# A change to a kernel

A Trainium2 kernel in raw Bass for eight cores. Each change is traced through the code before it is run; then its result is given, and at the end why.

## The inputs

The reference program's inputs, by name, type and shape, before any split over the cores:

~~~text
x: float32 [8, 128, 256]
ctx_2048: float32 [8, 128, 256]
mask_BxS2_bk0: bool [8, 128]
L0_xattn_W_qkv: float32 [768, 256]
L0_xattn_W_o: float32 [256, 256]
L0_xattn_beta_q: float32 []
L0_xattn_beta_k: float32 []
L0_xattn_gate: float32 []
L0_xattn_log_tau: float32 []
L0_ffn_gate_w: float32 [256, 8]
L0_ffn_w1: float32 [8, 256, 128]
L0_ffn_b1: float32 [8, 128]
L0_ffn_w2: float32 [8, 128, 256]
L0_ffn_b2: float32 [8, 256]
L0_ffn_shared_w1: float32 [256, 256]
L0_ffn_shared_b1: float32 [256]
L0_ffn_shared_w2: float32 [256, 256]
L0_ffn_shared_b2: float32 [256]
L1_xattn_Wq: float32 [256, 256]
L1_xattn_Wk: float32 [256, 256]
L1_xattn_Wv: float32 [256, 256]
L1_ffn_gate_w: float32 [8, 256]
L1_ffn_w1: float32 [8, 256, 176]
L1_ffn_w3: float32 [8, 256, 176]
L1_ffn_w2: float32 [8, 176, 256]
L1_ffn_sw1: float32 [256, 352]
L1_ffn_sw3: float32 [256, 352]
L1_ffn_sw2: float32 [352, 256]
L2_ffn_router_w: float32 [64, 256]
L2_ffn_gate_up_proj: float32 [64, 128, 256]
L2_ffn_down_proj: float32 [64, 256, 64]
L2_ffn_shared_gate_w: float32 [64, 256]
L2_ffn_shared_up_w: float32 [64, 256]
L2_ffn_shared_down_w: float32 [256, 64]
L2_ffn_shared_expert_gate_w: float32 [1, 256]
L3_xattn_Wh: float32 [2, 128, 128]
L3_xattn_wg_w: float32 [256, 256]
L3_xattn_wo_w: float32 [256, 256]
L3_xattn_gn_gamma: float32 [256]
L3_xattn_gn_beta: float32 [256]
L3_ffn_w_gate: float32 [256, 8]
L3_ffn_w_gate_up: float32 [8, 256, 256]
L3_ffn_w_down: float32 [8, 128, 256]
L3_ffn_w_sh_gate_up: float32 [256, 1024]
L3_ffn_w_sh_down: float32 [512, 256]
~~~

## The kernel

This version passes the check below. Parts that the changes do not touch are left out, as marked.

~~~python
from contextlib import ExitStack
import concourse.bass as bass
from concourse import mybir
F32 = mybir.dt.float32
F32R = mybir.dt.float32r
U8 = mybir.dt.uint8
ALU = mybir.AluOpType
ACT = mybir.ActivationFunctionType
AX = mybir.AxisListType
P = 128
D = 256
K = D // P
CORES = 8
B = 8
SQ = P // B
T = B * P
LN_EPS = 1e-5
RMS_EPS = 1e-6
GN_EPS = 1e-3
HEADS1 = 32
HD1 = D // HEADS1
G4 = 4 * HD1
GROUPS1 = D // G4
PAIR = 2 * SQ
STEP = 3 * SQ
HALF = HEADS1 // K
ROWS = P // 2
QUART = HALF // 2
TASKS = [(0, 1, True), (1, 1, True), (2, 1, True), (4, 1, False), (3, 1, True), (5, 1, False), (6, 2, False)]
# ... lines 30 to 36 stand in the diff
NEG = -3.0e38
class Ffn:
    def __init__(self, experts, unit, shared, gate_rows, top, up, act, widths, shared_last=False):
        self.experts, self.gate_rows, self.top, self.up, self.act = experts, gate_rows, top, up, act
        rows = [(unit, e) for e in range(experts)]
        rows = rows + [(shared, experts)] if shared_last else [(shared, None)] + rows
        edges = [sum(u for u, _ in rows[:i]) for i in range(len(rows) + 1)]
        self.groups, at = [], 0
        for width in widths:
            cut = [(max(a, at), min(b, at + width), e) for a, b, (_, e) in zip(edges, edges[1:], rows)]
            self.groups.append(Group(up, at, width, [(a - at, b - a, e) for a, b, e in cut if b > a]))
            at += width
        assert at == edges[-1]
class Group:
    def __init__(self, up, first, width, segments):
        self.up, self.first, self.width, self.segments = up, first, width, segments
        self.chunks = [(a, min(P, width - a)) for a in range(0, width, P)]
        self.down_at = up * K * width
        self.down_cols = len(self.chunks) * D
        self.cols = self.down_at + self.down_cols
FFN = [
    Ffn(8, 128, 256, 8, 2, 1, ACT.Gelu, [256, 512, 384, 128]),
    Ffn(8, 176, 352, 8, 2, 2, ACT.Silu, [352, 512, 512, 256, 128]),
    Ffn(64, 64, 64, 65, 8, 2, ACT.Silu, [512] * 7 + [384, 192], shared_last=True),
    Ffn(8, 128, 512, 8, 2, 2, ACT.Silu, [512, 512, 384, 128]),
]
GROUPS = [g for f in FFN for g in f.groups]
BASE = [sum(len(f.groups) for f in FFN[:n]) for n in range(len(FFN) + 1)]
MAXW = 512
DOWNW = max(g.down_cols for g in GROUPS)
SPLIT0 = BASE[1]
POOL_SPLIT = [BASE[1], BASE[1] + 1, BASE[1] + 2]
# ... lines 69 to 77 stand in the diff
_at = WHT_AT + K * P
for _f in FFN:
    GATE_AT.append(_at)
    _at += K * _f.gate_rows
REST_W = _at
F0_HIDDEN = sum(g.width for g in FFN[0].groups)
EARLY = 2 * K * D + 2 * K * D + F0_HIDDEN + 5 * B * HEADS1
RING, HIGHS = 12800, 8192
EARLY_AT = RING - EARLY
KF_AT = HIGHS - K * T - B * D
def places(sizes, room):
    spans, at = [], 0
    for n in sizes:
        at = 0 if at + n > room else at
        spans.append((at, at + n))
        at += n
    over = [max([j for j in range(i) if spans[j][0] < b and spans[j][1] > a], default=None) for i, (a, b) in enumerate(spans)]
    return spans, over
RING_SPANS, RING_OVER = places([g.down_at for g in GROUPS], RING)
HIGH_SPANS, HIGH_OVER = places([g.down_at for g in GROUPS[SPLIT0:]], HIGHS)
LATER_LOADS = sorted([(RING_OVER[g], 0, g) for g in range(11, len(GROUPS))] + [(g - DOWN_SLOTS + 2, 1, g) for g in range(8, len(GROUPS))])
SPLIT_BLOCKS = [2 * n + 1 for n in range(1, len(FFN))]
def program(nc, x_in, ident_in, coef_in, attn0_in, ctx_t, ctx_n, kv_in, rest_in, mask_in, b1_in, b2_in,
            gamma_in, beta_in, decay_in, headmask_in, w_in, out):
    with ExitStack() as ctx:
        def sb(name, shape, dt=F32):
            return ctx.enter_context(nc.sbuf_tensor(name, shape, dt))
        def sem(name):
# ... lines 106 to 120 left out
        kv_w = sb_early("kv_w", [P, K, 2 * D])
        kss, k_a, k_b, k_h, k_y = (sb_early(n, [P, B * HEADS1]) for n in ("kss", "k_a", "k_b", "k_h", "k_y"))
# ... lines 123 to 128 left out
        kf = turned_keys.enter_context(nc.sbuf_tensor("kf", [P, B, D], F32))
# ... lines 130 to 134 left out
        cn = sb("cn", [P, B, D + 1])
# ... lines 136 to 151 left out
        qd = sb("qd", [P, K, B * STEP])
        ed = sb("ed", [P, B * STEP])
# ... lines 154 to 156 left out
        with nc.sbuf_tensor("ksq", [P, B, D], F32) as ksq:
            pass
        v3 = sb("v3", [P, B, D])
# ... lines 160 to 162 left out
        vo = sb("vo", [P, B, GROUPS1, 2 * G4])
        qsq, qn = sb("qsq", [P, D]), sb("qn", [P, D])
        qss, q_y, q_a, q_b, q_h = (sb(n, [P, HEADS1]) for n in ("qss", "q_y", "q_a", "q_b", "q_h"))
        minus_means, wo_means = sb("minus_means", [P, B]), sb("wo_means", [P, K])
# ... lines 167 to 177 left out
        qx = phase1.enter_context(nc.sbuf_tensor("qx", [P, K, B // 2, QUART, 2 * SQ], F32))
# ... lines 179 to 187 left out
        ps = ctx.enter_context(nc.psum_tensor("ps", [P, 8, 512], F32))
# ... lines 189 to 208 left out
        v3_ps, v3_ready, diag_zero = sem("v3_ps"), sem("v3_ready"), sem("diag_zero")
# ... lines 210 to 214 left out
        kv_ps, kf_ready, vo_ready, ksq_ready = sem("kv_ps"), sem("kf_ready"), sem("vo_ready"), sem("ksq_ready")
        kt_ps, kt_ready = sem("kt_ps"), sem("kt_ready")
        vals_ps, sk_ready, mixed_out = sem("vals_ps"), sem("sk_ready"), [sem("mixed_out0"), sem("mixed_out1")]
# ... lines 218 to 247 left out
        def halves_of(g):
            n = GROUPS[g].down_at
            return (0, n // 2), (n // 2, n)
        def loaded(g):
            return up_loaded[g % UP_SEMS], 16 * (g // UP_SEMS + 1)
        def lows(g):
            return len([i for i in range(SPLIT0, g + 1) if i not in POOL_SPLIT])
        def pool_lows(g):
            return len([i for i in range(SPLIT0, g + 1) if i in POOL_SPLIT])
        def row_spans(group):
            full = sum(P for _, size in group.chunks if size == P)
            spans = [(group.width - full, slice(full, full + P))] if full < group.width else []
            return spans + ([(P, slice(0, full))] if full else [])
        def xt_count(block):
            return block + 1 if block < 4 else block
        def keys(b):
            return slice(b * P, (b + 1) * P)
        def batches(j):
            b, n, _ = TASKS[j]
            return slice(b, b + n)
        def tasks_for(first, end):
            return max(j for j, (b, n, _) in enumerate(TASKS) if b < end and b + n > first) + 1
        def with_values(j):
            return len([t for t in TASKS[:j + 1] if t[2]])
        def own(windows):
            if len(windows.shape) == 3:
                return windows.rearrange("p k (b t) -> p k b t", t=STEP)[:, :, :, 0:SQ]
            return windows.rearrange("p (b t) -> p b t", t=STEP)[:, :, 0:SQ]
# ... lines 276 to 281 stand in the diff
        def mixed(c, r):
            return (rr[:, c, r, :, :].rearrange("p h (b t) -> p h b t", t=SQ),
                    ps[:, 4 + 2 * c + r, :].rearrange("p (b h t) -> p h b t", b=B, h=4))
        LAST_UNIT = len(UNITS) - 1
        def unit_heads(u):
            return [slice(0, QUART), slice(QUART, HALF)] if u == LAST_UNIT else [slice(0, HALF)]
        def score_banks(u):
            return 2 * (u % 2)
        def mixes(c, r):
            return 4 * c + 4 + (r if c == K - 1 else 0)
        B1_BANKS = [(0, slice(1024, F0_HIDDEN)), (1, slice(0, 512)), (4, slice(512, 1024))]
        GATE_BANK, UP_BANK, HT_BANK, Y_BANK, X_BANK = 0, 2, 4, 6, 7
# ... lines 294 to 300 stand in the diff
            sp.dma_start(x[:, :], x_in).then_inc(ld_x, 16)
            sp.dma_start(ident[:, :], ident_in).then_inc(ld_ident, 16)
            sp.dma_start(attn0_w[:, 0, :, :].rearrange("p k d -> p (k d)"), attn0_in[:, 0:K * D]).then_inc(ld_a0, 16)
            for k in range(K):
                sp.dma_start(ct[:, k, :], ctx_t[k * P:(k + 1) * P, :]).then_inc(ld_ct[k], 16)
            for k in range(K):
                sp.dma_start(kv_w[:, k, :], kv_in[:, k * 2 * D:(k + 1) * 2 * D]).then_inc(ld_kv[k], 16)
            sp.dma_start(cn[:, :, 0:D], ctx_n.rearrange("b p d -> p b d")).then_inc(ld_cn, 16)
            sp.dma_start(attn0_w[:, 1, :, :].rearrange("p k d -> p (k d)"), attn0_in[:, K * D:2 * K * D]).then_inc(ld_wo, 16)
            sp.dma_start(rest_w[:, GATE_AT[0]:], rest_in[:, GATE_AT[0]:]).then_inc(ld_gates, 16)
            KV_AT = EARLY_AT + 2 * K * D + F0_HIDDEN
            def load_up(g):
                n, (a, b) = GROUPS[g].down_at, RING_SPANS[g]
                if RING_OVER[g] is not None:
                    sp.wait_ge(up_ps, RING_OVER[g] + 1)
                if b > EARLY_AT:
                    sp.wait_ge(y_ps, 1)
                if b > EARLY_AT + 2 * K * D:
                    sp.wait_ge(z_ready, SPLIT0)
                if b > KV_AT:
                    sp.wait_ge(vals_ps, 2)
                if b > KV_AT + 2 * K * D:
                    sp.wait_ge(sk_ready, 2 * len(UNITS) if b > RING - B * HEADS1 else 1)
                sp.dma_start(weights(g, 0, n), w_in[g][:, 0:n]).then_inc(loaded(g)[0], 16)
            def load_down(g):
                a, n, last = GROUPS[g].down_at, GROUPS[g].down_cols, g - DOWN_SLOTS
                if last >= 0:
                    sp.wait_ge(dn_ps, last + 1)
# ... lines 329 to 364 left out
        def _(pool):
# ... lines 366 to 377 left out
            pool.memset(vo[:, :, :, G4:2 * G4], 1.0).then_inc(const_ready, 1)
# ... lines 379 to 389 left out
            pool.wait_ge(kt_ps, B // 2)
# ... lines 391 to 399 left out
        def _(pe):
            def stay_busy(steps, bank=X_BANK):
                for _ in range(steps):
                    pe.matmul(ps[:, bank, 0:P], spare[:, :], spare[:, :], start=True, stop=True)
            def turn(block):
                stay_busy(WARM_TURN[block], bank=UP_BANK + 1 if block == 2 else X_BANK)
# ... lines 406 to 413 left out
                stay_busy(WARM_TURNED[block], bank=HT_BANK + 1 if block == 3 else UP_BANK + 1)
# ... lines 415 to 417 left out
            def project(dst, w, source):
                for k in range(K):
                    last = pe.matmul(dst, source(k), w(k), start=k == 0, stop=k == K - 1)
                return last
            def own_products(dst, weights, moving, steps, ready=()):
                for k in range(steps):
# ... lines 424 to 426 left out
                    for i in range(2):
                        for b in range(i, B, 2):
# ... lines 429 to 431 left out
            def own_keys(bank, ready=()):
                return own_products(lambda rows: ps[rows, bank, 0:P], lambda k, c: qd[:, k, c],
                                    lambda k, b: ct[:, k, keys(b)], K, ready)
            def own_context(bank, width):
                return own_products(lambda rows: ps[rows, bank, 0:width], lambda _, c: ed[:, c], lambda _, b: cn[:, b, 0:width], 1)
            def residual(block):
                if block:
                    pe.wait_ge(x_added, block)
                else:
                    pe.wait_ge(ld_x, 16)
                pe.matmul(ps[:, Y_BANK, 0:D], ident[:, :], x[:, :], start=True, stop=False)
            def centred_residual(block, width):
                pe.wait_ge(xn_ready, 2 * block + 2)
                pe.matmul(ps[:, Y_BANK, 0:width], ident[:, :], xn[:, 0:width], start=True, stop=False)
            def keys_values(j, steps=range(K)):
                b, n, values = TASKS[j]
                if j == 0:
                    pe.wait_ge(b1_ready, 1)
                if j == 1:
                    pe.wait_ge(b1_ready, 3)
                if TASK_BANKS[j] in TASK_BANKS[:j]:
                    before = max(i for i in range(j) if TASK_BANKS[i] == TASK_BANKS[j])
                    pe.wait_ge(vo_ready, with_values(before))
                width = 2 * D if values else D
                for i in range(n):
                    for k in steps:
                        if j == 0:
                            pe.wait_ge(ld_kv[k], 16)
                        last = pe.matmul(ps[:, TASK_BANKS[j], i * D:i * D + width], ct[:, k, keys(b + i)], kv_w[:, k, 0:width],
                                         start=k == 0, stop=k == K - 1)
                if K - 1 in steps:
                    last.then_inc(kv_ps, 1)
            def key_turns(w):
# ... lines 465 to 475 stand in the diff
                pe.wait_ge(ones_ready, 1)
                for halves, row in ((b1_hi, b1_h), (b1_lo, b1_l)):
                    for i, (bank, c) in enumerate(B1_BANKS):
                        pe.wait_ge(halves, i + 1)
                        last = pe.matmul(ps[:, bank, 0:c.stop - c.start], ones_r[:, :], row[:, c], start=row is b1_h, stop=row is b1_l)
                        if row is b1_l:
                            last.then_inc(b1_ps, 1)
            def attend0():
                pe.wait_ge(spare_ready, 1)
                stay_busy(WARM_START)
                pe.wait_ge(ld_ident, 16)
                turn(0)
                bias_rows()
                pe.wait_ge(ld_a0, 16)
                for e in range(K):
                    for k in range(K):
                        last = pe.matmul(ps[:, Q_BANKS[e], 0:P], attn0_w[:, 0, k, e * P:(e + 1) * P], tokens(0, k),
                                         start=k == 0, stop=k == K - 1)
                    last.then_inc(q_ps[e], 1)
                pe.wait_ge(ld_ct[0], 16)
                pe.wait_ge(qd_ready[0], 1)
                own_keys(3, ready=[(ld_ct[1], 16), (qd_ready[1], 1)]).then_inc(sc_ps, 1)
                for j in SORT_TASKS:
                    keys_values(j)
                pe.wait_ge(ep_ready, 1)
                pe.transpose(ps[:, 5, 0:P], ep[:, :], ident[:, :]).then_inc(ept_ps, 1)
                keys_values(GAP_TASK, steps=[0])
# ... lines 503 to 516 left out
            def up(g):
# ... lines 518 to 520 left out
                if g < SPLIT0:
                    pe.wait_ge(*loaded(g))
                    project(ps[:, UP_BANK + g % 2, 0:group.width],
# ... lines 524 to 528 left out
                    pe.wait_ge(wup_rest, pool_lows(g))
                else:
                    pe.wait_ge(wup_lo, lows(g))
                parts = [(k, xt_h, half) for k in range(K) for half in (highs, low_halves)] + [(k, xt_l, highs) for k in range(K)]
                for m in range(2):
                    dst = ps[:, (GATE_BANK, UP_BANK)[m] + g % 2, 0:group.width]
                    for p, (k, src, half) in enumerate(parts):
                        if g in BASE and m == 0 and src is xt_l:
                            pe.wait_ge(xl_ready, BASE.index(g))
                        a = (m * K + k) * group.width
                        last = pe.matmul(dst, src[:, k, :], half(g, a, a + group.width), start=p == 0, stop=p == len(parts) - 1)
                last.then_inc(up_ps, 1)
            def hidden_turn(g):
                pe.wait_ge(h_ready, g + 1)
                if g >= 2:
                    pe.wait_ge(ht_ready, g - 1)
                for a, size in GROUPS[g].chunks:
                    last = pe.transpose(ps[0:size, HT_BANK + g % 2, a:a + P], hid[:, g % 2, a:a + size], ident[:, :])
                last.then_inc(ht_ps, 1)
            def down(g, first, last_group):
                group, slot = GROUPS[g], g % DOWN_SLOTS
                pe.wait_ge(ht_ready, g + 1)
                pe.wait_ge(down_loaded[slot], 16 * (g // DOWN_SLOTS + 1))
                for c, (a, size) in enumerate(group.chunks):
                    last = pe.matmul(ps[:, Y_BANK, 0:D], ht[0:size, g % 2, a:a + P], down_ring[0:size, slot, c * D:(c + 1) * D],
                                     start=first and c == 0, stop=last_group and c == len(group.chunks) - 1)
                last.then_inc(dn_ps, 1)
            def experts(n):
# ... lines 557 to 563 stand in the diff
                turn(2 * n + 1)
                if n == 2:
                    centred_residual(5, D)
                if n == 0:
                    pe.wait_ge(ld_gates, 16)
                project(ps[:, HT_BANK + 1, 0:f.gate_rows], lambda k: router(n, k), lambda k: tokens(2 * n + 1, k)).then_inc(lg_ps, 1)
                if n:
                    pe.wait_ge(xh_ready, n)
                for i in range(count + 2):
                    if n == 1 and i == 1:
                        pe.wait_ge(v3_ready, 2)
                    if i < count:
                        up(g0 + i)
                    if 1 <= i <= count:
                        hidden_turn(g0 + i - 1)
                    if n == 0 and i < len(TASKS_AFTER):
                        for j in TASKS_AFTER[i]:
                            keys_values(j)
                    if n == 0 and i == 0:
                        pe.wait_ge(gate_ready, 1)
                        pe.transpose(ps[0:f.experts + 1, X_BANK, 0:P], gates[:, 0:f.experts + 1], ident[:, :]).then_inc(gt_ps, 1)
                    if n == 0 and i == 1:
                        pe.wait_ge(ld_b2, 16)
                        pe.wait_ge(gt_ready, 1)
                        pe.matmul(ps[:, Y_BANK, 0:D], gt[:, :], b2[:, :], start=False, stop=False)
                    if n == 0 and i < len(TURNS_AFTER):
                        for w in TURNS_AFTER[i]:
                            key_turns(w)
                    if i >= 2:
                        down(g0 + i - 2, n == 3 and i == 2, i == count + 1)
            def values3(b):
                for h in range(2):
                    at_ = (b % 2) * D + h * P
                    last = pe.matmul(ps[:, V3_BANKS[b // 2], at_:at_ + P], ct[:, h, keys(b)],
                                     rest_w[:, WH_AT + h * P:WH_AT + (h + 1) * P], start=True, stop=True)
# ... lines 599 to 626 stand in the diff
                            rows = slice(r * ROWS, (r + 1) * ROWS)
                            last = pe.matmul(ps[:, score_banks(u) + r, t * QUART * SQ:(t + 1) * QUART * SQ], kt[rows, c, keys(2 * w + t)],
                                             qx[rows, c, w, :, t * SQ:(t + 1) * SQ], start=True, stop=True)
# ... lines 630 to 637 stand in the diff
                        if r < len(unit_heads(u)):
                            pe.wait_ge(e1_ready, u + r + 1)
                        for t in range(2):
                            b = 2 * w + t
                            for s in range(2):
                                a = t * HALF * SQ + (2 * r + s) * 4 * SQ
                                last = pe.matmul(ps[2 * G4 * s:2 * G4 * (s + 1), 4 + 2 * c + r, b * 4 * SQ:(b + 1) * 4 * SQ],
                                                 vo[:, b, 4 * c + 2 * r + s, :], e1[:, u % 4, a:a + 4 * SQ],
                                                 start=True, stop=True)
                        if r + 1 == 2 or u == LAST_UNIT:
                            last.then_inc(o1_ps, 1)
                def output_turn(c, r):
                    pe.wait_ge(mixed_out[r], c + 1)
                    for h in range(4):
                        last = pe.transpose(ps[:, 4 + 2 * c + r, h * P:(h + 1) * P], rr[:, c, r, h, :], ident[:, :])
                    last.then_inc(rrt_ps, 1)
# ... lines 654 to 663 stand in the diff
                for b in range(4):
                    values3(b)
            def attend2():
                pe.wait_ge(ld_gb, 32)
                pe.matmul(ps[:, 0, :], spare[0:1, :], gb_row[:, :], start=True, stop=True).then_inc(gb_ps, 1)
                turn(4)
                pe.wait_ge(qd_ready[0], 2)
                own_keys(4, ready=[(qd_ready[1], 2)]).then_inc(sc_ps, 1)
                for b in (4, 5):
# ... lines 673 to 680 stand in the diff
            def retain():
                for h in range(2):
# ... lines 683 to 689 stand in the diff
                pe.matmul(ps[:, 1, 0:D], xt[:, 0, :], rest(1, 0), start=True, stop=False)
                for h in range(2):
                    pe.wait_ge(qd_ready[h], 3)
                    own_products(lambda rows: ps[rows, HEAD_BANKS[h], 0:P], lambda _, c: qd[:, h, c],
                                 lambda _, b: ct[:, h, keys(b)], 1).then_inc(a_ps, 1)
                pe.matmul(ps[:, 1, 0:D], xt[:, 1, :], rest(1, 1), start=False, stop=True).then_inc(wg_ps, 1)
                for h in range(2):
                    if h == 0:
                        pe.wait_ge(ld_headmask, 16)
                    pe.wait_ge(a_ready, h + 1)
                    last = pe.matmul(ps[:, 3, h * SQ:(h + 1) * SQ], a_own[:, h * P:(h + 1) * P], headmask[:, HALF:HALF + SQ],
                                     start=True, stop=True)
                last.then_inc(at_ps, 1)
                pe.wait_ge(offset_ready, 2)
                centred_residual(6, D + 1)
                pe.wait_ge(ad_ready, 1)
                pe.wait_ge(v3_ready, 4)
                for h in range(2):
                    cols = slice(h * P, (h + 1) * P)
                    last = own_products(lambda rows: ps[rows, 4, cols], lambda _, c: qd[:, h, c], lambda _, b: v3[:, b, cols], 1)
                last.then_inc(o3_ps, 1)
                pe.wait_ge(wgb_ready, 1)
                for k in range(K):
                    last = pe.transpose(ps[:, 0, k * P:(k + 1) * P], wbet[:, k * P:(k + 1) * P], ident[:, :])
                last.then_inc(wbt_ps, 1)
                stay_busy(WARM_GROUP_NORM)
                pe.wait_ge(wo_ready, 1)
                pe.wait_ge(wbt_ready, 1)
                for k in range(K):
                    last = pe.matmul(ps[:, Y_BANK, 0:D + 1], wbet_t[:, k, :], wo_c[:, k, :], start=False, stop=k == K - 1)
                last.then_inc(shift_ps, 1)
                for k in range(K):
                    pe.wait_ge(y3_ready, k + 1)
                    pe.transpose(ps[:, TURN_BANKS[k], 0:P], yn[:, k * P:(k + 1) * P], ident[:, :]).then_inc(y3t_ps, 1)
                for k in range(K):
                    pe.wait_ge(y3t_ready[k], 1)
                    last = pe.matmul(ps[:, OUT_BANK, 0:D + 1], qt[:, k, :], wo_c[:, k, :], start=k == 0, stop=k == K - 1)
                last.then_inc(y_ps, 1)
            attend0()
            experts(0)
            attend1()
            experts(1)
            attend2()
            experts(2)
            retain()
            experts(3)
        @block_.scalar
        def _(act):
            def copy(dst, src):
                return act.activation(dst, src, ACT.Copy)
            def keys_values(j):
                b, n, values = TASKS[j]
                act.wait_ge(kv_ps, j + 1)
                copy(kf[:, batches(j), :].rearrange("p b d -> p (b d)"), ps[:, TASK_BANKS[j], 0:n * D]).then_inc(kf_ready, 1)
                if j == 0:
                    act.wait_ge(const_ready, 3)
                if values:
                    copy(vo[:, b, :, 0:G4], ps[:, TASK_BANKS[j], D:2 * D].rearrange("p (g e) -> p g e", e=G4)).then_inc(vo_ready, 1)
# ... lines 748 to 754 stand in the diff
            def x_copy(block):
                act.wait_ge(xn_ready, 2 * (block + 1))
                copy(x[:, :], ps[:, Y_BANK, 0:D]).then_inc(x_added, 1)
            def table(function):
                act.activation(unused[:, :], rms_eps[:, :], function)
            def centre(rows):
                act.wait_ge(av_ps, 1)
                act.wait_ge(means_ready, 1)
                for b in range(rows.start, rows.stop):
                    act.activation(cn[:, b, 0:D], cn[:, b, 0:D], ACT.Identity, bias=minus_means[:, b:b + 1]).then_inc(centred, 1)
            def weights_out(n):
                act.wait_ge(ept_ps, n)
                if n == 1:
                    act.wait_ge(diag_zero, 2)
                copy(own(ed[:, :]), ps[:, 5, 0:P].rearrange("p (b t) -> p b t", t=SQ)).then_inc(ed_ready, 1)
            def high_up(g, parts=(0, 1)):
                act.wait_ge(*loaded(g))
                if HIGH_OVER[g - SPLIT0] is not None:
                    act.wait_ge(up_ps, SPLIT0 + HIGH_OVER[g - SPLIT0] + 1)
                elif HIGH_SPANS[g - SPLIT0][1] > KF_AT:
                    act.wait_ge(kt_ps, B // 2)
                    act.wait_ge(ksq_ready, len(TASKS))
                for a, b in [halves_of(g)[p] for p in parts]:
                    copy(highs(g, a, b), weights(g, a, b)).then_inc(wup_hi, 1)
            def values3(w):
                act.wait_ge(v3_ps, w + 1)
                copy(v3[:, 2 * w:2 * w + 2, :], ps[:, V3_BANKS[w], :].rearrange("p (b d) -> p b d", b=2)).then_inc(v3_ready, 1)
            def experts(n):
# ... lines 783 to 786 left out
                if n == 1:
                    values3(0)
                    values3(1)
# ... lines 790 to 796 left out
                for i in range(count + 1):
# ... lines 798 to 813 left out
                    if n == 0 and i == 1:
                        centre(slice(CENTRED_FIRST, B))
                    if n == 0 and i == 0:
                        act.wait_ge(gt_ps, 1)
                        copy(gt[:, :], ps[0:f.experts + 1, X_BANK, 0:P]).then_inc(gt_ready, 1)
# ... lines 819 to 821 left out
                    if n == 0 and i < len(TURNS_AFTER):
                        for w in TURNS_AFTER[i]:
                            key_copy(w)
# ... lines 825 to 840 left out
            act.dma_start(b1_row[:, :], b1_in.rearrange("(o c) -> o c", o=1)).then_inc(ld_b1, 16)
            act.dma_start(cvec[:, :], coef_in.rearrange("(o c) -> o c", o=1).broadcast_to([P, 4])).then_inc(ld_coef, 16)
            act.wait_ge(ld_b1, 16)
            for _, c in B1_BANKS:
                copy(b1_h[:, c], b1_row[:, c]).then_inc(b1_hi, 1)
            for i, (bank, c) in enumerate(B1_BANKS):
                act.wait_ge(b1_ps, i + 1)
                copy(b1[:, c], ps[:, bank, 0:c.stop - c.start]).then_inc(b1_ready, 1)
            act.wait_ge(ld_coef, 16)
            act.activation(cwork[:, 0:1], cvec[:, 2:3], ACT.Exp, scale=-1.0)
            act.activation(cwork[:, 1:2], cvec[:, 3:4], ACT.Exp).then_inc(coef_exp, 1)
            act.wait_ge(negm_ready, 1)
            act.activation(ex[:, :], sc[:, :], ACT.Exp, bias=negm[:, :]).then_inc(ex_ready, 1)
            act.wait_ge(const_ready, 2)
            table(ACT.Gelu)
            for j in SORT_TASKS[:-1]:
                keys_values(j)
            weights_out(1)
            keys_values(SORT_TASKS[-1])
            act.wait_ge(avt_ps, 1)
            copy(avt[:, 0, :], ps[:, AV_BANKS[0], 0:P]).then_inc(av_ready[0], 1)
            centre(slice(0, CENTRED_FIRST))
            x_copy(1)
            keys_values(GAP_TASK)
            keys_values(END_TASK)
            experts(0)
            def values(i):
# ... lines 868 to 874 stand in the diff
            act.wait_ge(rstd_ready, 3)
# ... lines 876 to 895 stand in the diff
            act.wait_ge(gb_ps, 1)
            copy(gb[:, :], ps[:, 0, :]).then_inc(gb_ready, 1)
            table(ACT.Exp)
            act.wait_ge(negm_ready, 2)
# ... lines 900 to 909 stand in the diff
                act.activation(a_own[:, h * P:(h + 1) * P], ps[:, HEAD_BANKS[h], 0:P], ACT.Copy, scale=rstd[:, :]).then_inc(a_ready, 1)
            act.wait_ge(wg_ps, 1)
            act.activation(wr[:, :], ps[:, 1, 0:D], ACT.Relu, scale=rstd[:, :]).then_inc(wr_ready, 1)
            act.wait_ge(wbt_ps, 1)
            copy(wbet_t[:, :, :].rearrange("p k t -> p (k t)"), ps[:, 0, 0:D]).then_inc(wbt_ready, 1)
            act.wait_ge(y3t_ps, 1)
            copy(qt[:, 0, :], ps[:, TURN_BANKS[0], 0:P]).then_inc(y3t_ready[0], 1)
            act.wait_ge(shift_ps, 1)
            copy(shifted[:, :], ps[:, Y_BANK, 0:D + 1]).then_inc(shift_ready, 1)
            experts(3)
        @block_.vector
        def _(dve):
            steps = [0]
            def step(instruction):
                instruction.then_inc(dve_step, 1)
                steps[0] += 1
                return steps[0]
            def after(instruction):
                dve.wait_ge(dve_step, step(instruction))
            def moments(src):
                after(dve.bn_stats(stat[:, 0:6], src))
                after(dve.bn_aggr(mv[:, :], stat[:, 0:6]))
            def norm(block):
                done = {1: (y_ps, 1), 2: (dn_ps, BASE[1]), 4: (dn_ps, BASE[2]), 6: (dn_ps, BASE[3])}
                src = x[:, :]
                if block in done:
                    dve.wait_ge(*done[block])
                    src = ps[:, Y_BANK, 0:D]
                elif block:
# ... lines 939 to 1035 left out
            def hidden(n, g):
# ... lines 1037 to 1042 left out
                if group.up == 2 and len(group.segments) > 1 and all(n_ == size for _, n_, _ in group.segments):
# ... lines 1044 to 1046 left out
                    v = ps[:, UP_BANK + g % 2, 0:group.width]
# ... lines 1048 to 1053 left out
                for a, size, e in group.segments:
                    u = slice(a, a + size)
                    h, s, v = hid[:, g % 2, u], s_act[:, g % 2, u], ps[:, UP_BANK + g % 2, u]
                    if group.up == 1 and e is None:
                        last = dve.tensor_copy(h, s)
                    elif group.up == 1:
                        last = dve.tensor_scalar(h, s, gates[:, e:e + 1], None, ALU.mult)
                    elif e is None:
# ... lines 1062 to 1072 left out
            def experts(n):
# ... lines 1074 to 1092 left out
                if n == 0:
                    dve.wait_ge(b1_ready, 3)
                    at_ = 0
                    for i in range(count + 1):
                        if i:
                            hidden(n, g0 + i - 1)
                        if i < count:
# ... lines 1100 to 1103 left out
                            dve.scalar_tensor_tensor(zb[:, g % 2, 0:w], ps[:, UP_BANK + g % 2, 0:w], rstd[:, :], b1[:, at_:at_ + w],
# ... lines 1105 to 1129 left out
            def attend1():
# ... lines 1131 to 1165 left out
                                          norms[:, :, heads].unsqueeze(3).broadcast_to([P, 2, QUART, SQ]),
                                          ALU.mult).then_inc(sk_ready, 1)
                def mixed_copy(c, r):
                    dve.wait_ge(o1_ps, mixes(c, r))
                    dve.tensor_copy(*mixed(c, r)).then_inc(mixed_out[r], 1)
                ahead = 3
                for u in range(ahead):
                    queries(u)
                for u in range(len(UNITS)):
                    scaled(u)
                    if u + ahead < len(UNITS):
                        queries(u + ahead)
                    if u == len(UNITS) - 3:
                        mixed_copy(0, 1)
                dve.wait_ge(x_added, 2)
                def attended(c):
                    dve.wait_ge(rrt_ps, 2 * c + 2)
                    def heads(r, s):
                        parts = ps[:, 4 + 2 * c + r, s * G4:]
                        return bass.AP(tensor=parts.tensor, offset=parts.offset,
                                       ap=[list(parts.ap[0]), [2 * G4, 2], [P + HD1, 4], [1, HD1]])
                    def recips(r):
                        return r1[:, 16 * c + 8 * r:16 * c + 8 * r + 8].rearrange("p (g h) -> p g h", h=4)
                    own_cols = slice(c * P, (c + 1) * P)
                    for r in range(2):
                        last = step(dve.reciprocal(recips(r), heads(r, 1)[:, :, :, 0]))
                    dve.wait_ge(dve_step, last)
                    for r in range(2):
# ... lines 1194 to 1199 stand in the diff
                dve.bn_stats(stat[:, 0:6], x[:, 0:P])
                attended(1).then_inc(x_added, 1)
            def attend2():
                norm(4)
                dve.tensor_copy(offset, mv[:, 0:1]).then_inc(offset_ready, 1)
                diagonal(TOKEN_BANKS, xt_ps, 5)
                dve.wait_ge(rstd_ready, 5)
                after(dve.tensor_scalar(rstd_s[:, :], rstd[:, :], D ** -0.5, None, ALU.mult))
                dve.wait_ge(sc_ps, 2)
                after(dve.scalar_tensor_tensor(sc[:, :], ps[:, 4, 0:P], rstd_s[:, :], maskb[:, :], ALU.mult, ALU.add))
                dve.tensor_reduce(negm[:, :], sc[:, :], AX.X, ALU.max, negate=True).then_inc(negm_ready, 1)
                low_up(BASE[2] + 2, parts=[1])
                dve.wait_ge(ex_ready, 2)
                after(dve.tensor_reduce(esum[:, :], ex[:, :], AX.X, ALU.add))
                after(dve.reciprocal(rsum[:, :], esum[:, :]))
                after(dve.tensor_scalar(rsum[:, :], rsum[:, :], valid[:, :], None, ALU.mult))
                dve.wait_ge(y_ps, 2)
                for c in (slice(0, P), slice(P, D + 1)):
                    dve.scalar_tensor_tensor(xn[:, c], ps[:, Y_BANK, c], rsum[:, :], xn[:, c], ALU.mult, ALU.add).then_inc(xn_ready, 1)
            def retain():
                norm(6)
                dve.tensor_tensor(offset, offset, mv[:, 0:1], ALU.add).then_inc(offset_ready, 1)
                turned(6)
                diagonal(Z_BANKS, z3_ps, 1)
                after(dve.tensor_reduce(wo_means[:, :], w_out, AX.X, ALU.add))
                after(dve.tensor_scalar(wo_c[:, :, D], wo_means[:, :], 1.0 / D, None, ALU.mult))
                dve.tensor_tensor(wo_c[:, :, 0:D], w_out, wo_c[:, :, D].unsqueeze(2).broadcast_to([P, K, D]), ALU.subtract).then_inc(wo_ready, 1)
                dve.wait_ge(at_ps, 1)
# ... lines 1228 to 1230 left out
                dve.tensor_scalar(own(qd[:, :, :]), at[:, :].rearrange("p (h s) -> p h s", h=2).unsqueeze(2).broadcast_to([P, 2, B, SQ]),
# ... lines 1232 to 1278 left out
def kernel(**inputs):
# ... lines 1280 to 1334 left out
    return cat([r.results[c]["y_out"].reshape(B, SQ, D) for c in range(CORES)], axis=1)
~~~

## The check

Each version is built for the chip and then run in the instruction-level simulator with its race detector on. The run must end, and the outputs must be finite and agree with the reference within bounds. A version can fail by a data race, a semaphore race, a deadlock, NaN or inf, wrong values, a read of memory that it has not written, or a refusal by the build. The simulator fills memory that was never written with NaN and refuses most reads of bytes that still belong to an earlier tile.

## Change 1, to the kernel above

~~~diff
--- before.py
+++ after.py
@@ -30,7 +30,8 @@
 TASK_BANKS = [0, 1, 0, 4, 1, 0, 1]
 SORT_TASKS, GAP_TASK, END_TASK = [0, 1, 2], 3, 4
 TASKS_AFTER = [[5], [6]]
-TURNS_AFTER = [[], [0], [1], [2], [3]]
+TURNS_AFTER = [[], [0], [1]]
+LATE_TURNS, LATE_TURN_BANKS = [2, 3], {2: 0, 3: 1}
 CENTRED_FIRST = 5
 SUMS_AFTER = {0: (0, 3), 2: (3, 6), 3: (6, 8)}
 CLIP = 54
@@ -69,9 +70,9 @@
 UP_SEMS, DOWN_SLOTS = 8, 4
 WARM_START = 6
 WARM_SUM = [0, 0]
-WARM_TURN = [0, 0, 5, 0, 1, 1, 3, 1]
-WARM_TURNED = [1, 1, 1, 1, 1, 0, 1, 1]
-WARM_QUERIES, WARM_GROUP_NORM = 1, 2
+WARM_TURN = [0, 0, 2, 0, 1, 1, 0, 1]
+WARM_TURNED = [1, 1, 1, 1, 1, 0, 0, 1]
+WARM_QUERIES, WARM_WEIGHTS, WARM_GROUP_NORM = 1, 2, 2
 WH_AT = 3 * K * D
 WHT_AT = WH_AT + K * P
 GATE_AT = []
@@ -276,6 +277,8 @@
         def window(b):
             a = b * STEP - b % 2 * SQ
             return slice(a, a + PAIR)
+        def turned_keys_bank(w):
+            return LATE_TURN_BANKS.get(w, X_BANK)
         def pair(b):
             return slice(b // 2 * PAIR, (b // 2 + 1) * PAIR)
         UNITS = [(c, w) for c in range(K) for w in range(B // 2)]
@@ -294,7 +297,7 @@
         Q_BANKS, AV_BANKS, Z_BANKS = [2, 5], [5, 3], [0, 3]
         TOKEN_BANKS = [UP_BANK, X_BANK]
         HEAD_BANKS, TURN_BANKS, OUT_BANK = [2, 5], [5, 3], 1
-        V3_BANKS = [1, 3, 1, 3]
+        V3_BANKS, VALUE_BANKS = [1, 3, 1, 4], [4, 7]
         block_ = ctx.enter_context(nc.Block())
         @block_.sync
         def _(sp):
@@ -465,11 +468,11 @@
                 pe.wait_ge(kf_ready, tasks_for(2 * w, 2 * w + 2))
                 if w == 0:
                     pe.wait_ge(gt_ready, 1)
-                else:
+                elif w not in LATE_TURNS:
                     pe.wait_ge(kt_ready, w)
                 for k in range(K):
                     for t in range(2):
-                        last = pe.transpose(ps[:, X_BANK, (2 * k + t) * P:(2 * k + t + 1) * P],
+                        last = pe.transpose(ps[:, turned_keys_bank(w), (2 * k + t) * P:(2 * k + t + 1) * P],
                                             kf[:, 2 * w + t, k * P:(k + 1) * P], ident[:, :])
                 last.then_inc(kt_ps, 1)
             def bias_rows():
@@ -557,7 +560,7 @@
                 f, count, g0 = FFN[n], len(FFN[n].groups), BASE[n]
                 if n == 2:
                     pe.wait_ge(gb_ready, 1)
-                    pe.wait_ge(v3_ready, 4)
+                    pe.wait_ge(v3_ready, 3)
                 if n < 2:
                     stay_busy(WARM_SUM[n], bank=GATE_BANK)
                     residual(2 * n + 1)
@@ -599,28 +602,30 @@
                 if b % 2:
                     last.then_inc(v3_ps, 1)
             def attend1():
-                pe.wait_ge(kt_ready, B // 2)
+                for w in LATE_TURNS:
+                    key_turns(w)
                 turn(2)
                 pe.wait_ge(ld_rest, 16)
                 project(ps[:, 2, 0:D], lambda k: rest(0, k), lambda k: tokens(2, k)).then_inc(q1_ps, 1)
                 def values(b):
-                    last = project(ps[:, 4 + (b - B // 2) // 2, b % 2 * D:(b % 2 + 1) * D], lambda k: kv_w[:, k, D:2 * D],
+                    last = project(ps[:, VALUE_BANKS[(b - B // 2) // 2], b % 2 * D:(b % 2 + 1) * D], lambda k: kv_w[:, k, D:2 * D],
                                    lambda k: ct[:, k, keys(b)])
                     if b % 2:
                         last.then_inc(vals_ps, 1)
                 for b in range(B // 2, B - 1):
                     values(b)
-                stay_busy(WARM_QUERIES)
+                stay_busy(WARM_QUERIES, bank=UP_BANK + 1)
                 pe.wait_ge(qn_ready, 1)
                 for k in range(K):
                     last = pe.transpose(ps[:, Y_BANK, k * P:(k + 1) * P], qn[:, k * P:(k + 1) * P], ident[:, :])
                 last.then_inc(qnt_ps, 1)
-                values(B - 1)
                 def scores(u):
                     c, w = UNITS[u]
                     pe.wait_ge(kt_ready, w + 1)
                     pe.wait_ge(qx_ready, u + 1)
-                    if u >= 2:
+                    if u < 2:
+                        pe.wait_ge(kt_ready, B // 2)
+                    else:
                         pe.wait_ge(sk_ready, 2 * (u - 1))
                     for t in range(2):
                         for r in range(2):
@@ -630,8 +635,7 @@
                     last.then_inc(s1_ps, 1)
                 def mix(u):
                     c, w = UNITS[u]
-                    if u == 0:
-                        pe.wait_ge(vo_ready, B // 2 + 2)
+                    pe.wait_ge(vo_ready, B // 2 + max(1, w - 1))
                     if u == len(UNITS) // 2:
                         pe.wait_ge(qx_ready, len(UNITS))
                     for r in range(2):
@@ -654,10 +658,13 @@
                 for u in range(len(UNITS) + 2):
                     if u < len(UNITS):
                         scores(u)
-                    if u > LAST_UNIT:
-                        output_turn(0, u - LAST_UNIT - 1)
+                    if u == 1:
+                        values(B - 1)
                     if u >= 2:
                         mix(u - 2)
+                    if u == LAST_UNIT + 1:
+                        for r in range(2):
+                            output_turn(0, r)
                 for r in range(2):
                     output_turn(1, r)
                 pe.wait_ge(sk_ready, 2 * LAST_UNIT + 2)
@@ -673,8 +680,7 @@
                     values3(b)
                 pe.wait_ge(ex_ready, 2)
                 pe.transpose(ps[:, 5, 0:P], ex[:, :], ident[:, :]).then_inc(ept_ps, 1)
-                for b in (6, 7):
-                    values3(b)
+                stay_busy(WARM_WEIGHTS)
                 pe.wait_ge(ed_ready, 2)
                 pe.wait_ge(centred, B)
                 own_context(Y_BANK, D + 1).then_inc(y_ps, 1)
@@ -683,7 +689,9 @@
                     wt = rest_w[:, WHT_AT + h * P:WHT_AT + (h + 1) * P]
                     last = pe.matmul(ps[:, 5, h * P:(h + 1) * P], wt, wt, start=True, stop=True)
                 last.then_inc(g3_ps, 1)
+                values3(6)
                 turn(6)
+                values3(7)
                 pe.wait_ge(g3_ready, 1)
                 for h in range(2):
                     pe.matmul(ps[:, Z_BANKS[h], 0:P], g3[:, h, :], tokens(6, h), start=True, stop=True).then_inc(z3_ps[h], 1)
@@ -748,7 +756,7 @@
             def key_copy(w):
                 act.wait_ge(kt_ps, w + 1)
                 copy(kt[:, :, 2 * w * P:2 * (w + 1) * P],
-                     ps[:, X_BANK, :].rearrange("p (k t) -> p k t", k=K)).then_inc(kt_ready, 1)
+                     ps[:, turned_keys_bank(w), :].rearrange("p (k t) -> p k t", k=K)).then_inc(kt_ready, 1)
             def mixed_copy(c, r):
                 act.wait_ge(o1_ps, mixes(c, r))
                 copy(*mixed(c, r)).then_inc(mixed_out[r], 1)
@@ -868,7 +876,7 @@
                 b = B // 2 + 2 * i
                 act.wait_ge(vals_ps, i + 1)
                 copy(vo[:, b:b + 2, :, 0:G4].rearrange("p b g e -> p (b g) e"),
-                     ps[:, 4 + i, :].rearrange("p (g e) -> p g e", e=G4)).then_inc(vo_ready, 1)
+                     ps[:, VALUE_BANKS[i], :].rearrange("p (g e) -> p g e", e=G4)).then_inc(vo_ready, 1)
             first_groups(1)
             x_copy(2)
             act.wait_ge(q1_ps, 1)
@@ -876,20 +884,22 @@
             act.activation(qsq[:, :], ps[:, 2, 0:D], ACT.Square, scale=rstd[:, :]).then_inc(qsq_ready, 1)
             act.wait_ge(qss_ready, 1)
             act.activation(q_y[:, :], qss[:, :], ACT.Abs_reciprocal_sqrt, bias=rms_eps[:, :], scale=1.0 / HD1).then_inc(qrs_ready, 1)
+            for w in LATE_TURNS:
+                key_copy(w)
             values(0)
             table(ACT.Exp)
-            values(1)
             for u in range(len(UNITS)):
                 for i, heads in enumerate(unit_heads(u)):
                     act.wait_ge(sk_ready, 2 * u + (1 + i if u == LAST_UNIT else 2))
                     both = e1[:, u % 4, :].rearrange("p (b n) -> p b n", b=2)[:, :, heads.start * SQ:heads.stop * SQ]
                     act.activation(both, both, ACT.Exp, scale=HD1 ** -0.5).then_inc(e1_ready, 1)
+                if u == 0:
+                    values(1)
                 if u in (1, 3):
                     high_up(BASE[1] + 2, parts=[u // 2])
                 if u == len(UNITS) - 3:
                     mixed_copy(0, 0)
             mixed_copy(1, 0)
-            mixed_copy(1, 1)
             table(ACT.Silu)
             high_up(BASE[1] + 3)
             experts(1)
@@ -900,10 +910,10 @@
             act.activation(ex[:, :], sc[:, :], ACT.Exp, bias=negm[:, :]).then_inc(ex_ready, 1)
             weights_out(2)
             values3(2)
-            values3(3)
             experts(2)
             act.wait_ge(g3_ps, 1)
             copy(g3[:, :, :].rearrange("p h d -> p (h d)"), ps[:, 5, 0:D]).then_inc(g3_ready, 1)
+            values3(3)
             act.wait_ge(rstd_ready, 7)
             for h in range(2):
                 act.wait_ge(a_ps, h + 1)
@@ -1194,6 +1204,8 @@
                         cols = slice(c * P + r * ROWS, c * P + (r + 1) * ROWS)
                         last = step(dve.tensor_tensor(y1[:, cols].rearrange("p (g h d) -> p g h d", h=4, d=HD1), heads(r, 0),
                                                       recips(r).unsqueeze(3).broadcast_to([P, 2, 4, HD1]), ALU.mult))
+                    if c == 0:
+                        mixed_copy(1, 1)
                     dve.wait_ge(dve_step, last)
                     return dve.tensor_tensor(x[:, own_cols], x[:, own_cols], y1[:, own_cols], ALU.add)
                 after(attended(0))
~~~

### Trace

1. Hunks in order.
- Constants: `TURNS_AFTER` keeps key turns 0 and 1 in `experts(0)`. `LATE_TURNS = [2, 3]` use banks 0 and 1.
- Warm counts: blocks 2 and 6 change, and `WARM_WEIGHTS` is 2.
- `turned_keys_bank(w)`: 7 for w = 0, 1; 0 for w = 2; 1 for w = 3.
- `V3_BANKS` becomes [1, 3, 1, 4], and `VALUE_BANKS` is [4, 7], formerly 4 and 5.
- `key_turns`: late turns skip the `kt_ready` wait.
- `experts(2)`: `v3_ready` 3 in place of 4.
- `attend1` on PE: the opening `kt_ready` 4 wait goes and late turns enter. `values(7)` moves after `scores(1)`. `scores(0)` and `scores(1)` wait `kt_ready` 4. `mix` waits a per-window `vo_ready`. Output turns of c = 0 move after `mix(6)`.
- `attend2` and `retain`: `values3(6)` and `values3(7)` move into `retain`; two warm matmuls enter in bank 7.
- Scalar: late `key_copy`, `values(1)` after unit 0, `mixed_copy(1, 1)` removed, `values3(3)` after the g3 copy.
- Vector: `mixed_copy(1, 1)` inside `attended(0)`.

2. Late turns, banks 0 and 1. Could PE write over task data still being read? `TASK_BANKS` puts task 5 in bank 0 and task 6 in bank 1, the last users there in `experts(0)`, since its up products use banks 2 and 3. `tasks_for(4, 6)` covers tasks 3 and 5 and gives 6; `tasks_for(6, 8)` gives 7. Both tasks have values False, so the kf copy is the only reader. `pe.wait_ge(kf_ready, tasks_for(...))` closes both banks and also supplies kf.

3. The late copies. `key_copy(2)` waits `kt_ps` 3 and `key_copy(3)` waits 4. Each reads 512 columns, and the four transposes at (2k+t)*128 write all of them. `scores(0)` rewrites banks 0 and 1 only after `kt_ready` 4, which is also what makes kt complete. `scores(1)` uses banks 2 and 3: bank 2 held q1, whose consumers precede `qn_ready`; bank 3 holds only warm output and up products of `experts(0)`, which vector has already read.

4. The removed opening wait. `turn(2)` writes `TOKEN_BANKS`, 2 and 7, and bank 7 was last filled by key turn 1. Is `key_copy(1)` finished by then? The body of `turn` is left out, but its transposes consume xn of block 2. That comes from `norm(2)`, which waits `dn_ps` 4. The last down product needs `hid` of group 3, hence the scalar result for group 3, issued after iteration 2's `key_copy(1)`. The Trainium skill states that the scalar queue is strict FIFO. The same engine's later increment therefore follows that copy, and the warm matmuls of `turn(2)` go to bank 3. Bank 7 is free.

5. kf lifetime. kf now stays live into `attend1`. `KF_AT` = 8192 - 2048 - 2048 = 4096. The high spans of FFN 1 are (0, 1408), (1408, 3456), (3456, 5504), (5504, 6528). Groups 6 and 7 cross 4096, and `high_up` waits `kt_ps` 4 and `ksq_ready` 7 for them. Pool also waits `kt_ps` 4; its following lines are left out. PE reaches the late turns once `experts(0)` has ended, so the later count closes no visible cycle.

6. Values. `values(4)` and `values(5)` fill bank 4; `values(6)` writes bank 7 columns 0–255. Bank 7's token data was read to make xt, which the q1 product consumed first on PE (the wait itself sits in the left-out lines of `tokens`). `values(7)` fills columns 256–511 with complete groups, so the bank-wide flag clear of its `start` loses no partial sum. `vals_ps` goes 1, 2.

7. Can the moved `values(7)` deadlock? Scalar does `key_copy(2)`, `key_copy(3)`, `values(0)` with `vals_ps` 1, the unit 0 exponentials with `sk_ready` 2, then `values(1)` with `vals_ps` 2. PE does `scores(0)`, `scores(1)`, `values(7)`; these need `kt_ready` 4 and `qx_ready` 2. Vector issues three `queries` before scaling. No dependency points backwards. The ring load that waits `vals_ps` 2 first occurs for group 9, span (9600, 11648) against KV_AT 10496. That load already waits for `sk_ready` 1 too, since 11648 exceeds 11520, so a wait on scores is not new to it.

8. `mix` counts. Four tasks with values give `vo_ready` 4. Windows 0, 1, 2 wait 5, so `values(0)` has delivered batches 4 and 5 and freed bank 4 before `mix(0)`. Window 3 waits 6, covering batches 6 and 7. `mix(4)` is the first to write bank 7, behind `mix(3)`'s wait for 6, so the bank 7 copy is done. Its bank 6 keeps the `qx_ready` 8 wait.

9. Output turns and the moved copy. `o1_ps` reaches 7 after unit 6, then 8 and 9 in unit 7; `mixes(1, 1)` is 9. At u = 8 PE does `mix(6)`, then `output_turn(0, 0)` and `output_turn(0, 1)`, with `mixed_out` 1 each from the u = 5 copies. Does vector, standing in `attended(0)`, block `mix(7)`? That mix needs `e1_ready` 8 and 9, from `sk_ready` that vector finished before `attended`. So `o1_ps` 9 arrives, the copy reads bank 7, and `mixed_out[1]` reaches 2 before `output_turn(1, 1)` writes bank 7. Both increments of that semaphore now come from vector. A PSUM source and SBUF destination are legal there, as in `mixed_copy(0, 1)`.

10. Scalar without that copy enters `high_up(7)` after only `o1_ps` 8. Its destination 5504–6528 lies in the kf/kt part. Every score product was read before the last exponential, so kt is dead as well.

11. `attend2`. The warm matmuls in bank 7 follow `own_keys`, which waited `qd_ready[1]` 2, the diagonal's read of token bank 7. `xt_count` stops counting at block 4, consistent with no xt copy there. The next writer is `turn(5)`, on the same engine.

12. `experts(2)` and `retain`. Gate bank 1 held `values3(4)` and `values3(5)`, freed by `v3_ready` 3; bank 3 no longer holds values. `values3(6)` writes bank 4 after all downs of `experts(2)`, each of which waited `ht_ready`, so the hidden transposes there are copied. `values3(7)` raises `v3_ps` to 4; scalar copies after g3. The o3 products rewrite bank 4 only after `pe.wait_ge(v3_ready, 4)`. PE's `turn(6)` depends on vector's norm, and the printed scalar order puts the g3 copy before `values3(3)`, so no loop arises.

13. Weighing. No visible fault remains. The riskiest access is `turn(2)` on bank 7 without the old wait, closed by `dve.wait_ge(*done[block])` with `dn_ps` 4 through group 3's activation. Some risk remains in the left-out pool and `turn` lines. The forecast is a pass.

Verdict before the run: it passes the check (chance of passing: 85 in 100).

### Result

The version passed the check. It also gave the right result on a Trainium2 chip.

## Why change 1 passed

A near version failed with a data race:

~~~text
PsumBankConflict: PSUM bank conflict (core 0): PE WRITE(ps) and the earlier Activation READ(ps) both use PSUM bank 5, partitions 0-31, and nothing orders them: the earlier instruction is Activation instruction #59 and engine PE is only synchronized with Activation instructions through #58.
Prior Instruction I-1337 : ACT Activation wait:S[vals_ps]>=2 out=[dt.float32@vo_set+3072:[[4096, 128], [64, 16], [1, 32]]] in=[dt.float32@ps_set+2560:[[4096, 128], [1, 512]], 0, 1, 0] func=ActivationFunctionType.Copy  update:S[vo_ready]++1
[cut]
~~~

From that version to this one:

~~~diff
--- before.py
+++ after.py
@@ -298,5 +298,5 @@
         TOKEN_BANKS = [UP_BANK, X_BANK]
         HEAD_BANKS, TURN_BANKS, OUT_BANK = [2, 5], [5, 3], 1
-        V3_BANKS = [1, 3, 1, 4]
+        V3_BANKS, VALUE_BANKS = [1, 3, 1, 4], [4, 7]
         block_ = ctx.enter_context(nc.Block())
         @block_.sync
@@ -609,5 +609,5 @@
                 project(ps[:, 2, 0:D], lambda k: rest(0, k), lambda k: tokens(2, k)).then_inc(q1_ps, 1)
                 def values(b):
-                    last = project(ps[:, 4 + (b - B // 2) // 2, b % 2 * D:(b % 2 + 1) * D], lambda k: kv_w[:, k, D:2 * D],
+                    last = project(ps[:, VALUE_BANKS[(b - B // 2) // 2], b % 2 * D:(b % 2 + 1) * D], lambda k: kv_w[:, k, D:2 * D],
                                    lambda k: ct[:, k, keys(b)])
                     if b % 2:
@@ -615,5 +615,5 @@
                 for b in range(B // 2, B - 1):
                     values(b)
-                stay_busy(WARM_QUERIES)
+                stay_busy(WARM_QUERIES, bank=UP_BANK + 1)
                 pe.wait_ge(qn_ready, 1)
                 for k in range(K):
@@ -636,5 +636,5 @@
                 def mix(u):
                     c, w = UNITS[u]
-                    pe.wait_ge(vo_ready, B // 2 + max(0, w - 1))
+                    pe.wait_ge(vo_ready, B // 2 + max(1, w - 1))
                     if u == len(UNITS) // 2:
                         pe.wait_ge(qx_ready, len(UNITS))
@@ -877,5 +877,5 @@
                 act.wait_ge(vals_ps, i + 1)
                 copy(vo[:, b:b + 2, :, 0:G4].rearrange("p b g e -> p (b g) e"),
-                     ps[:, 4 + i, :].rearrange("p (g e) -> p g e", e=G4)).then_inc(vo_ready, 1)
+                     ps[:, VALUE_BANKS[i], :].rearrange("p (g e) -> p g e", e=G4)).then_inc(vo_ready, 1)
             first_groups(1)
             x_copy(2)
~~~

The place where this could most easily have broken is the second value copy, which the change moves behind the unit 0 exponential. In the near version it read bank 5 (`ps_set+2560`, 5 × 512). `mix(0)` writes banks 4 and 5 (`4 + 2 * c + r`, c = 0) and waited only `vo_ready` 4 + max(0, -1) = 4 and `e1_ready` 1. The message says PE was ordered only through Activation #58, while the copy is #59. #58 is likely the unit 0 exponential and the PE write likely `mix(0)` with r = 1; the message, as printed, names neither.

The earlier kernel kept values in 4 and 5 safely because `mix(0)` waited `vo_ready` for `B // 2 + 2` = 6.

Here `VALUE_BANKS` is [4, 7]. Bank 4 is free at `vo_ready` 5, the least any mix now waits. Bank 7 is first rewritten by `mix(4)`, behind `mix(3)`'s wait for 6. The move to bank 7 needs one more line: `stay_busy(WARM_QUERIES, bank=UP_BANK + 1)`, since the default bank 7 would overwrite columns 0–127 of `values(6)`; that variant was not run.

The rule is the skill's: two engines must not touch one PSUM bank and quadrant unordered.

The trace in hindsight. Step 8 decided it: its counts 5 and 6 and the first write of bank 7 by `mix(4)` recount correctly.

Step 5 is false in "The high spans of FFN 1 are (0, 1408), (1408, 3456), (3456, 5504), (5504, 6528)" and "Groups 6 and 7 cross 4096": five widths give a fifth span (6528, 7040), so group 8 lies there too, under the same waits.

Step 1 records that the values left bank 5 for bank 7, but no step says why, or that the `WARM_QUERIES` matmul had to leave bank 7. Steps 4, 5 and 6 rest partly on left-out lines of `turn`, `tokens`, the scalar loop and Pool. The pass settles step 13's doubts about `turn` and Pool for the simulator, and the chip run gave the right result.

To carry over. When a PSUM read is moved later on its engine, list every later access, read or write, to that bank and quadrant by another engine and check that its wait counts, directly or through another engine, that read itself, a later compute instruction or an explicit drain of that engine, not the instruction before it. When data moves to a bank that warm-up matmuls use by default, check those matmuls too.
